# A change to a kernel

A Trainium2 kernel in raw Bass. Each change is traced through the code before it is run; then its result is given, and at the end why.

## The inputs

From the reference program:

~~~python
kernel_name = 'mk_perceiver_d1_seqx_r8_b33bd4'
~~~

The reference program's inputs, by name, type and shape:

~~~text
x: float32 [4, 128, 128]
ctx_1024: float32 [4, 2048, 128]
L0_xattn_w_q: float32 [128, 1024]
L0_xattn_w_k: float32 [128, 1024]
L0_xattn_w_v: float32 [128, 1024]
L0_xattn_w_o: float32 [1024, 128]
L0_attn_W_Q: float32 [8, 128, 16]
L0_attn_W_K: float32 [8, 128, 16]
L0_attn_W_V: float32 [8, 128, 16]
L0_attn_W_G: float32 [128, 128]
L0_attn_W_O: float32 [128, 128]
L0_attn_gn_weight: float32 [128]
L0_attn_gn_bias: float32 [128]
L0_ffn_q_nw: float32 [255, 128]
L0_ffn_q_nb: float32 [255]
L0_ffn_q_w1: float32 [256, 128, 16]
L0_ffn_q_b1: float32 [256, 16]
L0_ffn_q_w2: float32 [256, 16, 128]
L0_ffn_q_b2: float32 [256, 128]
L0_ffn_k_nw: float32 [255, 128]
L0_ffn_k_nb: float32 [255]
L0_ffn_k_w1: float32 [256, 128, 16]
L0_ffn_k_b1: float32 [256, 16]
L0_ffn_k_w2: float32 [256, 16, 128]
L0_ffn_k_b2: float32 [256, 128]
L0_ffn_v_nw: float32 [255, 128]
L0_ffn_v_nb: float32 [255]
L0_ffn_v_w1: float32 [256, 128, 16]
L0_ffn_v_b1: float32 [256, 16]
L0_ffn_v_w2: float32 [256, 16, 128]
L0_ffn_v_b2: float32 [256, 128]
L0_ffn_f_nw: float32 [255, 128]
L0_ffn_f_nb: float32 [255]
L0_ffn_f_w1: float32 [256, 128, 16]
L0_ffn_f_b1: float32 [256, 16]
L0_ffn_f_w2: float32 [256, 16, 128]
L0_ffn_f_b2: float32 [256, 128]
~~~

## The kernel

This version passes the check below. Parts that the changes do not touch are left out, as marked.

~~~python
import concourse.bass as bass
from concourse import mybir
from contextlib import ExitStack
F32 = mybir.dt.float32
F32R = mybir.dt.float32r
BF16 = mybir.dt.bfloat16
I32 = mybir.dt.int32
ALU = mybir.AluOpType
ACT = mybir.ActivationFunctionType
AXX = mybir.AxisListType.X
P = 128
D = 128
B = 4
NK = 2048
H, DH = 16, 64
HEADS = B * H
PAIRS = HEADS // 2
PPB = H // 2
KT = NK // P
CH = 4
KPC = KT // CH
RH, RE = 8, 16
LEAVES, NODES, DEPTH, LW = 256, 255, 8, 16
NCH = LEAVES // P
W1 = D * LW
UP_ROW = W1 + LW
DOWN_ROW = W1 + D
EPS = 1e-5
QSCALE = DH ** -0.5
FSCALE = D ** -0.5
PE_AT = dict(of="PE", xn1_t=42, qk=43, vg=44, score0=45, score1=46, yv=47, gated_t=50, wo=51, xf_t=53,
             logits=54, logits_v=56, paths=55, path_v=57, qk_t=67, att=67.5, attp_t=69, attv=70, y_t=71, logits_f=72,
             path_f=73)
ACT_AT = dict(of="ACT", xn1_t=43, vg=45, square=48, gated_t=51, xf_t=54, down0=62, down1=64, down2=66, qk_t=67,
              att=68, attp_t=69, y_t=71, gelu=82, down3=84)
DVE_AT = dict(of="DVE", x1=41, xn1=42, rope=44, silu=45, decay0=46, decay1=47, norm=49, x2=52, xf=53, turns=55, turns_v=57, pick=56,
              pick_v=58, hid0=60, hid1=62, hid2=64, out0=65, out1=66, attmax=68, y=71, turns_f=72,
              pick_f=74, hid3=81)
POOL_AT = dict(of="Pool", root1=41, rope=44, mask_q=44, gate=49, root2=52, gather_up01=56, gather_up2=58,
# ... lines 40 to 42 left out
BEFORE_LAST_AT = {
    ("PE", "qk_t"): 72, ("PE", "att"): 73, ("PE", "attp_t"): 75, ("PE", "attv"): 76, ("PE", "y_t"): 77,
    ("PE", "logits_f"): 78, ("PE", "path_f"): 79,
    ("ACT", "qk_t"): 73, ("ACT", "att"): 74, ("ACT", "attp_t"): 75, ("ACT", "y_t"): 77, ("ACT", "gelu"): 90,
    ("ACT", "down3"): 92,
    ("DVE", "attmax"): 74, ("DVE", "y"): 76, ("DVE", "turns_f"): 79, ("DVE", "pick_f"): 80, ("DVE", "hid3"): 89,
    ("Pool", "res"): 80, ("Pool", "gather3"): 80, ("Pool", "up3"): 88, ("Pool", "weigh3"): 93, ("Pool", "fold3"): 93,
    ("Pool", "out3"): 93,
}
LAST_AT = {
    ("PE", "vg"): 43, ("DVE", "silu"): 48, ("PE", "logits_v"): 54, ("PE", "path_v"): 55, ("DVE", "turns_v"): 55, ("DVE", "pick_v"): 56,
    ("Pool", "gather_up2"): 56, ("Pool", "gather_down01"): 57, ("Pool", "gather_down2"): 57,
    ("Pool", "up1"): 59, ("Pool", "up2"): 59, ("Pool", "up3"): 75, ("Pool", "weigh3"): 78,
    ("DVE", "out2"): 68, ("DVE", "out3"): 82,
}
LAST = max(int(u) for t in (PE_AT, ACT_AT, DVE_AT, POOL_AT) for u in t.values() if u != t["of"])
SLOTS = H * (B - 1) + LAST // 2 + 1
def steps_at(table, slot, place):
    moved = {B - 2: BEFORE_LAST_AT, B - 1: LAST_AT}
    out = []
    for b in range(B):
        own = {k: u for (engine, k), u in moved.get(b, {}).items() if engine == table["of"]}
        out += [(k, b) for k, u in (table | own).items() if k != "of" and 2 * H * b + u == 2 * slot + place]
    return out
def shares(b, t):
    if b == B - 1:
        return (11, 10, 0) if t < 3 else (8, 5, 6)
    return LW, LW // 2, 0
def query_pair(slot):
    return (slot + 2) // 2 if slot % 2 == 0 and (slot + 2) // 2 < PAIRS else None
def o_pair(slot):
    return (slot - 5) // 2 if slot % 2 and 0 <= (slot - 5) // 2 < PAIRS else None
def wqk_pair(slot):
    return (slot + 3) // 2 if slot % 2 and (slot + 3) // 2 < PPB else None
def ring_items(slot):
    out = [("T", slot - 2, g) for g in range(CH)] if 0 <= slot - 2 < HEADS else []
    if any(pair(slot) is not None for pair in (query_pair, o_pair, wqk_pair)):
        out.append(("X", slot, 0))
    return out
VALUE_PE = {2: "turn0", 4: "join0", 6: "turn1", 8: "join1", 10: "turn2", 12: "join2", 14: "turn3", 16: "join3"}
BIAS_SLOT, WAYS_SLOT = 18, 20
RING, BY_DVE, BY_ACT = {}, {}, {}
# ... lines 85 to 91 left out
RING_ORDER = list(RING)
def program(nc, x, ctx_rows, ctx_t, wq_t, wk_t, w_v, w_o, w_small, xpos, decay, head_mask, gn_wb, node_w,
            node_b, up_rows, down_rows, leaf_ids, ident_in, out):
    es = ExitStack()
    with es:
        def sb(name, shape, dt=F32):
            return es.enter_context(nc.sbuf_tensor(name, shape, dt))
        def pb(name, shape):
            return es.enter_context(nc.psum_tensor(name, shape, F32))
        def sem(name):
            return es.enter_context(nc.semaphore(name))
# ... lines 103 to 119 left out
        ident = sb("ident", [P, P])
# ... lines 121 to 158 left out
        def by_head(w):
            return w.rearrange("(h p) d -> p h d", p=DH)
        def by_key_tile(chunk):
            return chunk.rearrange("p (k d) -> p k d", d=D)
        def up_rows_at(b, t):
            return leaf[(0, 1, 4, 0 if b == B - 1 else 2)[t]][:, 0:UP_ROW]
        def down_rows_at(b, t):
            if b == B - 1 and t < 3:
                return (prob_room[:, 0:DOWN_ROW], w_room[:, 0, :], w_room[:, 1, :])[t]
            return leaf[(2, 3, 1, 1 if b == B - 1 else 3)[t]][:]
        hid = sb("hid", [P, 4, LW])
        tree = sb("tree", [P, 4, D])
        done = tree[:, 3, :]
        att_nm, att_sum, att_r = sb("att_nm", [P, 1]), sb("att_sum", [P, 1]), sb("att_r", [P, 1])
        normed = [xn1_sb[:]] * (B - 1) + [stage[:, 0, 2 * P:3 * P]]
        transposed = [tr_sb[:]] * (B - 1) + [stage[:, 0, 0:2 * P].rearrange("p (a b) -> p a b", a=2)]
        res = sb("res", [P, D])
        ps_s = pb("ps_s", [P, NK])
        ps_ring = pb("ps_ring", [P, 2, 512])
        ps_av = pb("ps_av", [P, 512])
        ps_m = pb("ps_m", [P, 512])
        ps_rest = [ps_m[:]] * (B - 1) + [ps_s[:, 0:512]]
        xf_ps, y_ps, hid_ps = ps_av[:, 0:D], ps_av[:, D:2 * D], ps_ring[:, 0, 0:4 * LW].rearrange("p (t l) -> p t l", t=4)
        def logits_at(b, t):
            if b == B - 1 and t == 2:
                return ps_s[:, 512:512 + NCH * P]
            return ps_rest[b][:, LEAVES * (t % 2):LEAVES * (t % 2 + 1)]
        def paths_at(b, t):
            if b == B - 1 and t < 3:
                return ps_s[:, 1024 + LEAVES * t:1024 + LEAVES * (t + 1)]
            o = LEAVES * (0, 1, 1, 0)[t]
            return ps_rest[b][:, o:o + LEAVES]
        names = """
            ld_x ld_wqk ld_st0 ld_st1 ld_st2 ld_st3 ld_wvo ld_rest got_up0 got_up1 got_up2
            got_up3 got_down0 got_down1 got_down2 got_down3 ct_hi_ready c_hi_ready stored
            var_ready rstd_ready xn_ready xnt_done xnt_ready ld_wqk_rest wqk_done wqk_ready
            q0_done q0_ready ct_split c_split s_done negmax_ready exp_done ring_filled ring_free
            ring_taken roped root_ready gain_ready scaled ysq_ready wv_centred qmask_last hi_done av_done av_taken dve_link pool_link wv_turned wvt_ready wvo_done wvo_ready xn1_ready xn1t_done
            xn1t_ready gatedt_ready xft_ready qkt_ready apt_ready yt_ready qk_done qk_copied
            qkx_ready qmask_ready vg_done v_ready eg_ready silu_ready rsum_ready sc_done
            sm_ready y_done gated_ready gatedt_done wo_done xf_ready xft_done lg_done turned
            walked picked nb_turned nb_ready ways_built tally_ready ways_turned ways_ready up_ready hid_ready h_ready h_last relu_done xf_copied res_ready v_out_ready gelu_done weighed down_ready leaf_taken ff_pre
            xl_ready idx_ready qkt_done at_done nm_ready ap_ready apt_done yv_done y_ready
            yt_done out_ready""".split()
        S = {n: sem(n) for n in names}
        block = es.enter_context(nc.Block())
        def part(pair, kt):
            return (0, kt) if kt < KT // 2 else (1 + pair % 2, kt - KT // 2)
        def h_done(b, t):
            if t == 3:
                return S["gelu_done"], b + 1
            return (S["h_last"], t + 1) if b == B - 1 else (S["h_ready"], 3 * b + t + 1)
        def variances(b, i):
            return 2 + 3 * b + i
        def vg_at(b):
            return ps_s[:, 512:1024] if b == B - 1 else ps_m[:]
        def score_at(b, second):
            return ps_s[:, 1024 + 512 * second:1536 + 512 * second] if b == B - 1 else ps_m[:]
        def y_at(b):
            return ps_av[:, 0:P] if b == B - 1 else ps_m[:, 0:P]
        def masked_queries(engine, second):
            hs = slice(4 * second, 4 * second + 4)
            q = qk_x[:, 0:1, :].to_broadcast([P, 4, P])
            own_rows = hmask[:, hs].rearrange("p (h o) -> p h o", o=1).to_broadcast([P, 4, P])
            return engine.tensor_tensor(qmask[:, hs, :], q, own_rows, ALU.mult)
        def store(sp, b):
            sp.wait_ge(S["out_ready"], b + 1)
            sp.dma_start(out[b], done).then_inc(S["stored"], 16)
        @block.sync
        def _(sp):
            def load_ct(i):
                b, c = i // CH, i % CH
                if b:
                    sp.wait_ge(S["c_split"], CH * (b - 1) + c + 1)
                sp.dma_start(stage[:, c, :], ctx_t[b, :, 512 * c:512 * (c + 1)]).then_inc(S[f"ld_st{c}"], 16)
            def load_c(i):
                b, c = i // CH, i % CH
                sp.wait_ge(S["ct_split"], i + 1)
                rows = ctx_rows[b, 512 * c:512 * (c + 1), :]
                sp.dma_start(by_key_tile(stage[:, c, :]), rows.rearrange("(k p) d -> p k d", p=P))\
                    .then_inc(S[f"ld_st{c}"], 16)
            sp.dma_start(x_sb[:], x.rearrange("b p d -> p b d")).then_inc(S["ld_x"], 16)
            for c in range(CH):
                load_ct(c)
            sp.dma_start(wq_rows[:, 4:H, :], by_head(wq_t)[:, 4:H, :]).then_inc(S["ld_wqk_rest"], 16)
            sp.dma_start(wk_rows[:, 4:H, :], by_head(wk_t)[:, 4:H, :]).then_inc(S["ld_wqk_rest"], 16)
            sp.dma_start(wv, w_v).then_inc(S["ld_wvo"], 16)
            sp.dma_start(wo, by_head(w_o)).then_inc(S["ld_wvo"], 16)
            sp.dma_start(wsm[:], w_small).then_inc(S["ld_rest"], 16)
            sp.dma_start(xp[:], xpos).then_inc(S["ld_rest"], 16)
            sp.dma_start(dec[:], decay).then_inc(S["ld_rest"], 16)
            sp.dma_start(hmask[:], head_mask).then_inc(S["ld_rest"], 16)
            sp.dma_start(gn[:], gn_wb.partition_broadcast(P)).then_inc(S["ld_rest"], 16)
            sp.dma_start(nw[:, :, 0:NODES], node_w).then_inc(S["ld_rest"], 16)
            sp.dma_start(nb_rows[:, 0:NODES], node_b).then_inc(S["ld_rest"], 16)
            sp.dma_start(lid[:], leaf_ids.partition_broadcast(P)).then_inc(S["ld_rest"], 16)
            for c in range(CH):
                load_c(c)
            for b in range(B):
                if b + 1 < B:
                    for c in range(CH):
                        load_ct(CH * (b + 1) + c)
                    for c in range(CH):
                        load_c(CH * (b + 1) + c)
                if b >= 1:
                    store(sp, b - 1)
            store(sp, B - 1)
            sp.wait_ge(S["stored"], 16 * B)
        @block.tensor
        def _(pe):
            def mm(o, l, r, start=True, stop=True):
                return nc.tensor.matmul(o, l, r, start=start, stop=stop)
            def ring_slot(item):
                i = RING[item]
                if i >= 2:
                    before = RING_ORDER[i - 2]
                    if before in BY_DVE:
                        pe.wait_ge(S["ring_free"], BY_DVE[before])
                    if before in BY_ACT:
                        pe.wait_ge(S["ring_taken"], BY_ACT[before])
                return ps_ring[:, i % 2, :]
            def node_logits(b, t, x_t):
                o = logits_at(b, t)
                for c in range(NCH):
                    last = mm(o[:, P * c:P * (c + 1)], nw[:, t, P * c:P * (c + 1)], x_t)
                return last
            def tree_paths(b, t):
                for c in range(NCH):
                    last = mm(paths_at(b, t), right[:, t % 3, c, :], ways[:, c, :], c == 0, c == NCH - 1)
                return last
            def turn_ways():
                pe.wait_ge(S["nb_ready"], 1)
                pe.wait_ge(S["tally_ready"], 1)
                for c in range(NCH):
                    for half_no in range(NCH):
                        at = P * (NCH * c + half_no)
                        last = nc.tensor.transpose(ps_m[:, at:at + P], way_t[:, half_no, P * c:P * (c + 1)], ident[:])
                last.then_inc(S["ways_turned"], 1)
            def turn_biases():
                pe.wait_ge(S["ld_rest"], 16 * 8)
                pe.wait_ge(S["wvo_ready"], 4)
                pe.wait_ge(S["ways_built"], 1)
                for c in range(NCH):
                    last = nc.tensor.transpose(ps_m[:, 4 * c:4 * c + 4], nb_rows[:, P * c:P * (c + 1)], ident[0:4, 0:4])
                last.then_inc(S["nb_turned"], 1)
            def rest(k, b):
                m, tr, xn1 = ps_rest[b], transposed[b], normed[b]
                if k == "xn1_t":
# ... lines 307 to 310 left out
                    else:
                        pe.wait_ge(S["picked"], 4 * b)
                    pe.wait_ge(S["xn1_ready"], b + 1)
                    nc.tensor.transpose(m[:, P:2 * P], xn1, ident[:]).then_inc(S["xn1t_done"], 1)
                elif k == "qk":
# ... lines 316 to 349 left out
                elif k == "wo":
                    pe.wait_ge(S["gatedt_ready"], b + 1)
                    mm(m[:, 2 * P:3 * P], tr[:, 1, :], wsm[:, 6, :]).then_inc(S["wo_done"], 1)
                elif k == "xf_t":
                    pe.wait_ge(S["xf_ready"], b + 1)
                    nc.tensor.transpose(m[:, 0:P], xf[:], ident[:]).then_inc(S["xft_done"], 1)
                elif k == "logits":
                    pe.wait_ge(S["xft_ready"], b + 1)
# ... lines 358 to 367 left out
                elif k == "path_v":
                    pe.wait_ge(S["turned"], 3 * b + 2)
                    tree_paths(b, 2).then_inc(S["walked"], 1)
                elif k == "path_f":
                    pe.wait_ge(S["turned"], 3 * b + 3)
                    tree_paths(b, 3).then_inc(S["walked"], 1)
                elif k == "qk_t":
                    pe.wait_ge(S["leaf_taken"], 2 * b + 2)
                    pe.wait_ge(S["picked"], 4 * b + 3)
                    nc.tensor.transpose(m[:, 0:P], tree[:, 0, :], ident[:])
                    nc.tensor.transpose(m[:, P:2 * P], tree[:, 1, :], ident[:]).then_inc(S["qkt_done"], 1)
                elif k == "att":
                    pe.wait_ge(S["qkt_ready"], b + 1)
                    mm(m[:, 2 * P:3 * P], tr[:, 0, :], tr[:, 1, :]).then_inc(S["at_done"], 1)
                elif k == "attp_t":
                    pe.wait_ge(S["ap_ready"], b + 1)
                    nc.tensor.transpose(m[:, 3 * P:4 * P], xn1, ident[:]).then_inc(S["apt_done"], 1)
                elif k == "attv":
                    pe.wait_ge(S["apt_ready"], b + 1)
                    pe.wait_ge(S["v_out_ready"], b + 1)
                    mm(m[:, 0:P], tr[:, 0, :], tree[:, 2, :]).then_inc(S["yv_done"], 1)
                elif k == "y_t":
                    pe.wait_ge(S["y_ready"], b + 1)
                    nc.tensor.transpose(m[:, P:2 * P], y[:], ident[:]).then_inc(S["yt_done"], 1)
                elif k == "logits_f":
                    pe.wait_ge(S["yt_ready"], b + 1)
# ... lines 394 to 411 left out
            def transposes(n, g):
                pe.wait_ge(S["exp_done"], 2 * n + g // 2 + 1)
                o = ring_slot(("T", n, g))
                for i in range(KPC):
                    k = (KPC * g + i) * P
                    last = nc.tensor.transpose(o[:, i * P:(i + 1) * P], prob[:, n % 2, k:k + P], ident[:])
                last.then_inc(S["ring_filled"], 1)
# ... lines 419 to 432 left out
            def queries(pair, o):
                for j in range(2):
                    last = mm(o[:, j * P:(j + 1) * P], wqk[:, (2 * pair + j) % H, :], xn_t[:, pair // PPB, :])
                return last
            def wqk_products(pair, o):
                for j in range(2):
                    last = mm(o[:, j * D:(j + 1) * D], wq_rows[:, 2 * pair + j, :], wk_rows[:, 2 * pair + j, :])
                return last
# ... lines 441 to 467 left out
            for s in range(SLOTS):
# ... lines 469 to 492 left out
                if ("X", s, 0) in RING:
                    o = ring_slot(("X", s, 0))
                    if query_pair(s) is not None:
                        if 2 <= query_pair(s) < PPB:
                            pe.wait_ge(S["ring_taken"], BY_ACT[("X", s - 1, 0)])
                        last = queries(query_pair(s), o)
                    if wqk_pair(s) is not None:
                        pe.wait_ge(S["ld_wqk_rest"], 32)
                        last = wqk_products(wqk_pair(s), o[:, 2 * P:4 * P])
                    if o_pair(s) is not None:
                        pair = o_pair(s)
                        if pair % 2 == 0 and pair < PPB:
                            pe.wait_ge(S["wvo_ready"], pair // 2 + 1)
                        pe.wait_ge(S["av_taken"], pair + 1)
                        for j in range(2):
                            h = (2 * pair + j) % H
                            last = mm(o[:, j * P:(j + 1) * P], av_sb[:, j * P:(j + 1) * P], wvo[:, h, :])
                    last.then_inc(S["ring_filled"], 1)
                for k, b in steps_at(PE_AT, s, 1.5):
                    rest(k, b)
        @block.scalar
        def _(act):
            def rest(k, b):
                m, tr, xn1 = ps_rest[b], transposed[b], normed[b]
                if k == "xn1_t":
                    if b == B - 1:
                        act.wait_ge(S["c_split"], CH * B)
                    act.wait_ge(S["xn1t_done"], b + 1)
                    nc.scalar.copy(tr[:, 0, :], m[:, P:2 * P]).then_inc(S["xn1t_ready"], 1)
                elif k == "vg":
                    act.wait_ge(S["vg_done"], b + 1)
                    act.wait_ge(S["qkx_ready"], b + 1)
                    o = vg_at(b)
                    nc.scalar.copy(v_sb[:], o[:, 0:P]).then_inc(S["v_ready"], 1)
                    nc.scalar.copy(gate, o[:, P:2 * P])
                    nc.scalar.activation(silu[:], o[:, P:2 * P], ACT.Exp, scale=-1.0).then_inc(S["eg_ready"], 1)
                elif k == "square":
                    act.wait_ge(S["y_done"], b + 1)
                    nc.scalar.square(ysq, y_at(b)).then_inc(S["ysq_ready"], 1)
                elif k == "gated_t":
                    act.wait_ge(S["gatedt_done"], b + 1)
                    nc.scalar.copy(tr[:, 1, :], m[:, P:2 * P]).then_inc(S["gatedt_ready"], 1)
                elif k == "xf_t":
                    act.wait_ge(S["xft_done"], b + 1)
                    nc.scalar.copy(tr[:, 0, :], m[:, 0:P]).then_inc(S["xft_ready"], 1)
                    if b == B - 1:
                        nc.scalar.copy(xf_ps, xf[:]).then_inc(S["xf_copied"], 1)
                elif k == "qk_t":
                    act.wait_ge(S["qkt_done"], b + 1)
                    nc.scalar.copy(tr.rearrange("p a b -> p (a b)"), m[:, 0:2 * P])\
                        .then_inc(S["qkt_ready"], 1)
                elif k == "att":
                    act.wait_ge(S["nm_ready"], b + 1)
                    nc.scalar.activation(xn1, m[:, 2 * P:3 * P], ACT.Exp, bias=att_nm[:], scale=FSCALE,
                                         accum_out=att_sum[:]).then_inc(S["ap_ready"], 1)
                elif k == "attp_t":
                    act.wait_ge(S["apt_done"], b + 1)
                    nc.scalar.copy(tr[:, 0, :], m[:, 3 * P:4 * P]).then_inc(S["apt_ready"], 1)
                elif k == "y_t":
                    act.wait_ge(S["yt_done"], b + 1)
                    nc.scalar.copy(tr[:, 1, :], m[:, P:2 * P]).then_inc(S["yt_ready"], 1)
                    if b == B - 1:
                        nc.scalar.copy(y_ps, y[:]).then_inc(S["xf_copied"], 1)
                elif k == "gelu":
                    if b < B - 1:
                        act.wait_ge(S["hid_ready"], 4 * b + 4)
                    else:
                        act.wait_ge(S["ff_pre"], 1)
                    nc.scalar.activation(hid[:, 3, :], hid[:, 3, :], ACT.Gelu).then_inc(S["gelu_done"], 1)
            def down_part(b, t, second):
                if not second:
                    act.wait_ge(*h_done(b, t))
                    act.wait_ge(S[f"got_down{t}"], 16 * (b + 1))
                w, n = down_rows_at(b, t), shares(b, t)[1]
                for l in range(n // 4, n) if second else range(n // 4):
                    last = nc.scalar.activation(w[:, D * l:D * (l + 1)], w[:, D * l:D * (l + 1)], ACT.Copy,
                                                scale=hid[:, t, l:l + 1])
                if second:
                    last.then_inc(S["weighed"], 1)
            def upper_ct(i):
                b, c = i // CH, i % CH
                act.wait_ge(S[f"ld_st{c}"], 16 * (2 * b + 1))
                if b:
                    act.wait_ge(S["s_done"], CH * (H * b - 1) + c + 1)
                nc.scalar.copy(ct_hi[:, 512 * c:512 * (c + 1)], stage[:, c, :]).then_inc(S["ct_hi_ready"], 1)
            def upper_c(i):
                b, c = i // CH, i % CH
                act.wait_ge(S[f"ld_st{c}"], 16 * (2 * b + 2))
                if b:
                    act.wait_ge(S["av_done"], 2 * PPB * b - 1 + c // 2)
                nc.scalar.copy(c_hi[:, KPC * c:KPC * (c + 1), :], by_key_tile(stage[:, c, :]))\
                    .then_inc(S["c_hi_ready"], 1)
            act.dma_start(wq_rows[:, 0:4, :], by_head(wq_t)[:, 0:4, :]).then_inc(S["ld_wqk"], 16)
            act.dma_start(wk_rows[:, 0:4, :], by_head(wk_t)[:, 0:4, :]).then_inc(S["ld_wqk"], 16)
            act.dma_start(ident[:], ident_in).then_inc(S["ld_wqk"], 16)
            def wqk_scaled(first, count, src):
                return nc.scalar.activation(wqk[:, first:first + count, :], src.rearrange("p (h d) -> p h d", d=D),
                                            ACT.Copy, scale=QSCALE)
            def value_copy(k):
                i = int(k[4])
                if k[:4] == "turn":
                    act.wait_ge(S["wv_turned"], i + 1)
                    nc.scalar.copy(wv_t.rearrange("p h n -> p (h n)"), ps_m[0:DH, :])\
                        .then_inc(S["wvt_ready"], 1)
                else:
                    act.wait_ge(S["wvo_done"], i + 1)
                    nc.scalar.copy(wvo[:, 4 * i:4 * i + 4, :].rearrange("p h n -> p (h n)"), ps_m[:])\
                        .then_inc(S["wvo_ready"], 1)
# ... lines 601 to 670 left out
        def _(dve):
            links = [0]
            his = [0]
            def link(ins):
                links[0] += 1
                ins.then_inc(S["dve_link"], 1)
                dve.wait_ge(S["dve_link"], links[0])
            def tt(o, a, b_, op):
                return nc.vector.tensor_tensor(o, a, b_, op)
            def statistics(src):
                link(nc.vector.bn_stats(st6[:, 0, :], src))
                link(nc.vector.bn_aggr(mv[:, 0, :], st6[:, 0, :]))
            def normalised(dst, src, column):
                return nc.vector.tensor_scalar(dst, src, mv[:, 0, 0:1], rstd[:, column:column + 1],
                                               ALU.subtract, ALU.mult)
            def turns(b, t, count, m):
                lg = m.rearrange("p (t c n) -> p t c n", t=count, c=NCH)
                o, bias = right[:, t % 3:t % 3 + count], nb[:].rearrange("p c (t o) -> p t c o", o=1)[:, t:t + count]
                return tt(o, bias.to_broadcast([P, count, NCH, P]), lg, ALU.is_lt)
            def pick(b, t):
                dve.wait_ge(S["walked"], 3 * b + max(t, 1))
                return nc.vector.scalar_tensor_tensor(hit[:, t % 3], paths_at(b, t), -0.5, lid[:].rearrange("p e k -> p (e k)"),
                                                      ALU.is_gt, ALU.mult, accum_out=chosen[:, t:t + 1])\
                    .then_inc(S["picked"], 1)
            def hidden_layer(b, t):
                rows = up_rows_at(b, t)
                w = rows[:, 0:W1].rearrange("p (l d) -> p l d", l=LW)
                n = shares(b, t)[0]
                if b < B - 1:
                    dve.wait_ge(S["up_ready"], 4 * b + t + 1)
                    nc.vector.reduce_sum(hid[:, t, :], w, axis=AXX).then_inc(S["hid_ready"], 1)
                    return
                src = (xf_ps if t < 3 else y_ps).rearrange("p (o d) -> p o d", o=1).to_broadcast([P, LW - n, D])
                dve.wait_ge(S[f"got_up{t}"], 16 * (b + 1))
                dve.wait_ge(S["xf_copied"], 1 + t // 3)
                link(tt(w[:, n:LW, :], w[:, n:LW, :], src, ALU.mult))
                links[0] += 1
                nc.vector.reduce_sum(hid_ps[:, t, n:LW], w[:, n:LW, :], axis=AXX).then_inc(S["dve_link"], 1)
                dve.wait_ge(S["up_ready"], 4 * b + t + 1)
                link(nc.vector.reduce_sum(hid_ps[:, t, 0:n], w[:, 0:n, :], axis=AXX))
                if t < 3:
                    link(tt(hid_ps[:, t, :], hid_ps[:, t, :], rows[:, W1:UP_ROW], ALU.add))
                    nc.vector.tensor_scalar_max(hid[:, t, :], hid_ps[:, t, :], 0.0).then_inc(S["h_last"], 1)
                else:
                    tt(hid[:, t, :], hid_ps[:, t, :], rows[:, W1:UP_ROW], ALU.add).then_inc(S["ff_pre"], 1)
            def leaf_output(b, t, o, done_sem):
                rows = down_rows_at(b, t)
                own = shares(b, t)[2]
                if own:
                    dve.wait_ge(S[f"got_down{t}"], 16 * (b + 1))
                    dve.wait_ge(*h_done(b, t))
                    w = rows[:, D * (LW - own):W1].rearrange("p (l d) -> p l d", d=D)
                    h = hid[:, t, LW - own:LW].rearrange("p (l o) -> p l o", o=1).to_broadcast([P, own, D])
                    link(tt(w, w, h, ALU.mult))
                dve.wait_ge(S["weighed"], 4 * b + t + 1)
                dve.wait_ge(S["down_ready"], 2 * b + t + 1)
                first = 0 if b == B - 1 else LW // 2
                by_channel = rows[:, D * first:DOWN_ROW].rearrange("p (l d) -> p d l", d=D)
                nc.vector.reduce_sum(o, by_channel, axis=AXX).then_inc(done_sem, 1)
            def groups(ap):
                return ap.rearrange("p (h v) -> p h v", h=RH)
            def rest(k, b):
                m, tr, xn1 = ps_rest[b], transposed[b], normed[b]
# ... lines 734 to 737 left out
                elif k == "xn1":
                    dve.wait_ge(S["root_ready"], 3 * b + 1)
                    if b == B - 1:
                        dve.wait_ge(S["c_split"], CH * B)
                    normalised(xn1, x_sb[:, b, :], 0).then_inc(S["xn1_ready"], 1)
                elif k == "rope":
                    dve.wait_ge(S["qk_done"], b + 1)
                    roped = tt(qk_ab[:].rearrange("p a b -> p (a b)"), m, xp[:].rearrange("p a b -> p (a b)"), ALU.mult)
                    roped.then_inc(S["roped"], 1)
                    if b == B - 1:
                        dve.wait_ge(S["roped"], b + 1)
                        tt(qk_x[:], qk_a, qk_b, ALU.add).then_inc(S["qkx_ready"], 1)
                        dve.wait_ge(S["qkx_ready"], b + 1)
                        masked_queries(nc.vector, 0).then_inc(S["qmask_last"], 1)
# ... lines 752 to 782 left out
                elif k == "xf":
                    dve.wait_ge(S["root_ready"], 3 * b + 3)
                    normalised(xf[:], x2[:], 2).then_inc(S["xf_ready"], 1)
                elif k == "turns":
# ... lines 787 to 798 left out
                    pick(b, 2)
                elif k == "pick_f":
                    pick(b, 3)
                elif k[:3] == "hid":
                    hidden_layer(b, int(k[3]))
                elif k in ("out0", "out1", "out2"):
                    leaf_output(b, int(k[3]), tree[:, int(k[3]), :], S["v_out_ready" if k == "out2" else "leaf_taken"])
                elif k == "attmax":
                    dve.wait_ge(S["at_done"], b + 1)
                    link(nc.vector.reduce_max(att_nm[:], m[:, 2 * P:3 * P], axis=AXX))
                    nc.vector.tensor_scalar_mul(att_nm[:], att_nm[:], -FSCALE).then_inc(S["nm_ready"], 1)
                elif k == "y":
                    dve.wait_ge(S["ap_ready"], b + 1)
                    link(nc.vector.reciprocal(att_r[:], att_sum[:]))
                    dve.wait_ge(S["yv_done"], b + 1)
                    nc.vector.scalar_tensor_tensor(y[:], m[:, 0:P], att_r[:], xf[:], ALU.mult, ALU.add)\
                        .then_inc(S["y_ready"], 1)
                elif k == "out3":
                    if b >= 1:
                        dve.wait_ge(S["stored"], 16 * b)
                    leaf_output(b, 3, done, S["out_ready"])
            dve.wait_ge(S["ld_x"], 16)
            for t in range(B):
                links[0] += 1
                nc.vector.bn_stats(st6[:, t, :], x_sb[:, t, :]).then_inc(S["dve_link"], 1)
            dve.wait_ge(S["dve_link"], links[0])
            for t in range(B):
                links[0] += 1
                nc.vector.bn_aggr(mv[:, t, :], st6[:, t, :]).then_inc(S["dve_link"], 1)
            dve.wait_ge(S["dve_link"], links[0])
            nc.vector.tensor_scalar_add(var[:, 0:B], mv[:, :, 1], EPS).then_inc(S["var_ready"], 1)
            dve.wait_ge(S["rstd_ready"], 1)
# ... lines 831 to 833 left out
            last.then_inc(S["xn_ready"], 1)
            dve.wait_ge(S["hi_done"], 1)
            tt(q_lo[:, 0, :], ps_m[:, 0:2 * P], q_hi[:, 0, :].bitcast(F32), ALU.subtract).then_inc(S["q0_ready"], 1)
            his[0] = 1
            def lower(n, g):
                i = RING[("T", n, g)]
                his[0] += 1
                dve.wait_ge(S["hi_done"], his[0])
                pp, row = part(n // 2, KPC * g)
                at = (slice(None), pp, slice(row, row + KPC), slice(P * (n % 2), P * (n % 2 + 1)))
                tt(pt_lo[at], ps_ring[:, i % 2, :].rearrange("p (k q) -> p k q", k=KPC), pt_hi[at].bitcast(F32),
                   ALU.subtract).then_inc(S["ring_free"], 1)
            def max_half(n, e):
                dve.wait_ge(S["s_done"], CH * n + 2 * e + 2)
                links[0] += 1
                nc.vector.reduce_max(chunk_max[:, n % 2, e:e + 1], ps_s[:, 1024 * e:1024 * (e + 1)], axis=AXX)\
                    .then_inc(S["dve_link"], 1)
            def centre_values():
                dve.wait_ge(S["ld_rest"], 16 * 8)
                w = wsm[:, 4, :]
                link(nc.vector.reduce_sum(gsq[:], groups(w), axis=AXX))
                link(nc.vector.tensor_scalar_mul(gsq[:], gsq[:], 1.0 / RE))
                mean = gsq[:].rearrange("p (h o) -> p h o", o=1).to_broadcast([P, RH, RE])
                link(tt(groups(w), groups(w), mean, ALU.subtract))
                nc.vector.tensor_scalar_mul(gn[:, 0, :], gn[:, 0, :], RE ** 0.5).then_inc(S["wv_centred"], 1)
            def tally_ways():
                dve.wait_ge(S["ways_built"], 1)
                link(nc.vector.reduce_sum(tally, way_t[:, :, 0:NODES], axis=AXX))
                nc.vector.tensor_scalar(way_t[:, :, NODES], tally, -0.5, -0.5 * DEPTH, ALU.mult, ALU.add)\
                    .then_inc(S["tally_ready"], 1)
# ... lines 864 to 911 left out
        def _(pool):
            links = [0]
            def link(ins):
                links[0] += 1
                ins.then_inc(S["pool_link"], 1)
                pool.wait_ge(S["pool_link"], links[0])
            def root(column, n, src, sign=-1):
                return nc.gpsimd.tensor_tensor(rstd[:, column:column + n], src, half[:, int(sign > 0), 0:n], ALU.pow)
            def split_ct(i):
                c = i % CH
                o = slice(512 * c, 512 * (c + 1))
                pool.wait_ge(S["ct_hi_ready"], i + 1)
                nc.gpsimd.tensor_tensor(ct_lo[:, o], stage[:, i % CH, :], ct_hi[:, o].bitcast(F32), ALU.subtract)\
                    .then_inc(S["ct_split"], 1)
            def split_c(i):
                c = i % CH
                o = slice(KPC * c, KPC * (c + 1))
                pool.wait_ge(S["c_hi_ready"], i + 1)
                nc.gpsimd.tensor_tensor(c_lo[:, o, :], by_key_tile(stage[:, c, :]), c_hi[:, o, :].bitcast(F32),
                                        ALU.subtract)\
                    .then_inc(S["c_split"], 1)
            def gather_up(b, t):
                nc.gpsimd.indirect_dma_start(
                    out=up_rows_at(b, t), out_offset=None, in_=up_rows[t],
                    in_offset=bass.IndirectOffsetOnAxis(ap=idx[:, t:t + 1], axis=0),
                ).then_inc(S[f"got_up{t}"], 16)
            def gather_down(b, t):
                nc.gpsimd.indirect_dma_start(
                    out=down_rows_at(b, t), out_offset=None, in_=down_rows[t],
                    in_offset=bass.IndirectOffsetOnAxis(ap=idx[:, t:t + 1], axis=0),
                ).then_inc(S[f"got_down{t}"], 16)
# ... lines 943 to 955 left out
            def relu(b, t):
                pool.wait_ge(S["hid_ready"], 4 * b + t + 1)
                nc.gpsimd.tensor_scalar_max(hid[:, t, :], hid[:, t, :], 0.0).then_inc(S["h_ready"], 1)
            def weigh(b, t):
                _, lo, others = shares(b, t)
                hi = LW - others
                pool.wait_ge(*h_done(b, t))
                pool.wait_ge(S[f"got_down{t}"], 16 * (b + 1))
                rows = down_rows_at(b, t)
                w = rows[:, D * lo:D * hi].rearrange("p (l d) -> p l d", d=D)
                h = hid[:, t, lo:hi].rearrange("p (l o) -> p l o", o=1).to_broadcast([P, hi - lo, D])
                weighed = nc.gpsimd.tensor_tensor(w, w, h, ALU.mult)
                if t == 3:
                    links[0] += 1
                    weighed.then_inc(S["pool_link"], 1)
                    pool.wait_ge(S["res_ready"], b + 1)
                    weighed = nc.gpsimd.tensor_tensor(rows[:, W1:DOWN_ROW], rows[:, W1:DOWN_ROW], res[:], ALU.add)
                    if b < B - 1:
                        link(weighed)
                if b == B - 1:
                    weighed.then_inc(S["down_ready"], 1)
                elif t < 3:
                    link(weighed)
            def fold(b, t):
                rows = down_rows_at(b, t)
                pool.wait_ge(S["weighed"], 4 * b + t + 1)
                folded = nc.gpsimd.tensor_tensor(rows[:, W1 // 2:W1], rows[:, W1 // 2:W1], rows[:, 0:W1 // 2], ALU.add)
                if t < 2:
                    folded.then_inc(S["down_ready"], 1)
                else:
                    link(folded)
            def deep_fold(b, t):
                rows = down_rows_at(b, t)
                if t == 3 and b >= 1:
                    pool.wait_ge(S["stored"], 16 * b)
                for n in (W1 // 4, W1 // 8):
                    link(nc.gpsimd.tensor_tensor(rows[:, W1 - n:W1], rows[:, W1 - n:W1], rows[:, W1 - 2 * n:W1 - n],
                                                 ALU.add))
                link(nc.gpsimd.tensor_tensor(rows[:, W1 - D:W1], rows[:, W1 - D:W1], rows[:, W1 - 2 * D:W1 - D], ALU.add))
                o, done_sem = (tree[:, 2, :], S["v_out_ready"]) if t == 2 else (done, S["out_ready"])
                nc.gpsimd.tensor_tensor(o, rows[:, W1 - D:W1], rows[:, W1:DOWN_ROW], ALU.add).then_inc(done_sem, 1)
            def gather(b, t):
                pool.wait_ge(S["picked"], 4 * b + t + 1)
                nc.gpsimd.tensor_copy(idx[:, t:t + 1], chosen[:, t:t + 1]).then_inc(S["idx_ready"], 1)
                pool.wait_ge(S["idx_ready"], 4 * b + t + 1)
                gather_up(b, t)
# ... lines 1002 to 1069 left out
                    nc.gpsimd.tensor_tensor(res[:], y[:], x2[:], ALU.add).then_inc(S["res_ready"], 1)
# ... lines 1071 to 1110 left out
def _xpos_tables(np):
# ... lines 1112 to 1119 left out
    sign = np.tile(np.array([-1.0, 1.0], f), half)
    out = []
    for trig, sg in ((cos, None), (sin, sign)):
        for sc in (scale, (f(1.0) / scale).astype(f)):
            t = np.repeat((trig * sc).astype(f), 2, axis=-1)
            t = t if sg is None else t * sg[None, :]
            out.append(np.tile(t.T, (RH, 1)))
    return np.ascontiguousarray(np.stack(out, 1).astype(f))
def _decay(np):
    f = np.float32
    lo, hi = np.log(1.0 / 32.0), np.log(1.0 / 512.0)
    gam = (f(1.0) - np.exp(np.linspace(lo, hi, RH).astype(f)).astype(f)).astype(f)
    n, m = np.arange(P)[None, :], np.arange(P)[:, None]
    e = (n - m).astype(f)[None] * np.log(gam).astype(f)[:, None, None]
    d = np.where((n >= m)[None], np.exp(np.minimum(e, 0)), 0.0).astype(f)
    return np.ascontiguousarray(d.transpose(1, 0, 2))
def kernel(**inputs):
# ... lines 1137 to 1146 left out
    def rows(t, n):
        w = g[f"L0_ffn_{t}_w{n}"]
        w = (w.transpose(0, 2, 1) if n == 1 else w).reshape(LEAVES, W1)
        return np.concatenate([w, g[f"L0_ffn_{t}_b{n}"]], 1)
# ... lines 1151 to 1173 left out
    ap = {k[:-5]: nc.dram_tensor(k, v.shape, mb.dt.from_np(v.dtype), kind="ExternalInput").ap()
          for k, v in arrays.items()}
    out = nc.dram_tensor("out_dram", (B, P, D), mb.dt.float32, kind="ExternalOutput").ap()
# ... lines 1177 to 1181 left out
~~~

## The check

Each version is built for the chip and then run in the instruction-level simulator with its race detector on. The run must end, and the outputs must be finite and agree with the reference within bounds. A version can fail by a data race, a semaphore race, a deadlock, NaN or inf, wrong values, a read of memory that it has not written, or a refusal by the build. The simulator fills memory that was never written with NaN and refuses most reads of bytes that still belong to an earlier tile. The race detector takes semaphore waits and drains, with what follows from them, as order. Queue order serves between TensorE's matmuls and transposes, except in the row-tile case below; on another engine it does not order a compute instruction's write after an earlier compute instruction's read, whatever the distance. It also counts as data races, when nothing orders them, two engines on one PSUM bank and 32-partition quadrant, reads included; two matmuls from different row tiles of one tiling mode into one bank and quadrant; and two Pool instructions in which different Q7 cores both read or both write the same 16 partitions, the cores being counted from each operand's start partition. A wait on an engine's compute instruction covers its earlier compute instructions. Most reads of SBUF or PSUM bytes last written under another tensor's name are refused, padding included.

## Change 1, to the kernel above

~~~diff
--- before.py
+++ after.py
@@ -46,14 +46,19 @@
     ("ACT", "qk_t"): 73, ("ACT", "att"): 74, ("ACT", "attp_t"): 75, ("ACT", "y_t"): 77, ("ACT", "gelu"): 90,
     ("ACT", "down3"): 92,
     ("DVE", "attmax"): 74, ("DVE", "y"): 76, ("DVE", "turns_f"): 79, ("DVE", "pick_f"): 80, ("DVE", "hid3"): 89,
-    ("Pool", "res"): 80, ("Pool", "gather3"): 80, ("Pool", "up3"): 88, ("Pool", "weigh3"): 93, ("Pool", "fold3"): 93,
-    ("Pool", "out3"): 93,
+    ("Pool", "res"): 80, ("Pool", "gather3"): 80, ("Pool", "up3"): 88, ("Pool", "weigh3"): 99, ("Pool", "fold3"): 99,
+    ("Pool", "out3"): 99,
 }
 LAST_AT = {
     ("PE", "vg"): 43, ("DVE", "silu"): 48, ("PE", "logits_v"): 54, ("PE", "path_v"): 55, ("DVE", "turns_v"): 55, ("DVE", "pick_v"): 56,
-    ("Pool", "gather_up2"): 56, ("Pool", "gather_down01"): 57, ("Pool", "gather_down2"): 57,
-    ("Pool", "up1"): 59, ("Pool", "up2"): 59, ("Pool", "up3"): 75, ("Pool", "weigh3"): 78,
-    ("DVE", "out2"): 68, ("DVE", "out3"): 82,
+    ("Pool", "gather_up2"): 57, ("Pool", "gather_down01"): 56, ("Pool", "gather_down2"): 57,
+    ("Pool", "up1"): 59, ("Pool", "weigh0"): 60, ("Pool", "weigh1"): 61, ("Pool", "up2"): 62, ("Pool", "weigh2"): 66,
+    ("Pool", "up3"): 75, ("Pool", "weigh3"): 78,
+    ("PE", "sum0"): 64, ("PE", "sum1"): 64, ("PE", "att"): 66, ("PE", "attp_t"): 67, ("PE", "sum2"): 68,
+    ("PE", "attv"): 69, ("PE", "sum3"): 80,
+    ("ACT", "qk_t"): 65, ("ACT", "att"): 66, ("ACT", "attp_t"): 67, ("ACT", "v_copy"): 68, ("ACT", "gelu"): 80, ("ACT", "down3"): 82, ("ACT", "out_copy"): 83,
+    ("DVE", "out0"): 63, ("DVE", "out1"): 64, ("DVE", "hid2"): 65, ("DVE", "attmax"): 66, ("DVE", "out2"): 67,
+    ("DVE", "out3"): 82,
 }
 LAST = max(int(u) for t in (PE_AT, ACT_AT, DVE_AT, POOL_AT) for u in t.values() if u != t["of"])
 SLOTS = H * (B - 1) + LAST // 2 + 1
@@ -66,7 +71,7 @@
     return out
 def shares(b, t):
     if b == B - 1:
-        return (11, 10, 0) if t < 3 else (8, 5, 6)
+        return (11, 12, 0) if t < 3 else (8, 8, 4)
     return LW, LW // 2, 0
 def query_pair(slot):
     return (slot + 2) // 2 if slot % 2 == 0 and (slot + 2) // 2 < PAIRS else None
@@ -168,11 +173,11 @@
             return leaf[(2, 3, 1, 1 if b == B - 1 else 3)[t]][:]
         hid = sb("hid", [P, 4, LW])
         tree = sb("tree", [P, 4, D])
-        done = tree[:, 3, :]
         att_nm, att_sum, att_r = sb("att_nm", [P, 1]), sb("att_sum", [P, 1]), sb("att_r", [P, 1])
         normed = [xn1_sb[:]] * (B - 1) + [stage[:, 0, 2 * P:3 * P]]
         transposed = [tr_sb[:]] * (B - 1) + [stage[:, 0, 0:2 * P].rearrange("p (a b) -> p a b", a=2)]
         res = sb("res", [P, D])
+        done = tree[:, 3, :]
         ps_s = pb("ps_s", [P, NK])
         ps_ring = pb("ps_ring", [P, 2, 512])
         ps_av = pb("ps_av", [P, 512])
@@ -183,6 +188,9 @@
             if b == B - 1 and t == 2:
                 return ps_s[:, 512:512 + NCH * P]
             return ps_rest[b][:, LEAVES * (t % 2):LEAVES * (t % 2 + 1)]
+        def sum_at(t):
+            o = (0, P, 512, 1024)[t]
+            return ps_s[:, o:o + P]
         def paths_at(b, t):
             if b == B - 1 and t < 3:
                 return ps_s[:, 1024 + LEAVES * t:1024 + LEAVES * (t + 1)]
@@ -193,7 +201,7 @@
             got_up3 got_down0 got_down1 got_down2 got_down3 ct_hi_ready c_hi_ready stored
             var_ready rstd_ready xn_ready xnt_done xnt_ready ld_wqk_rest wqk_done wqk_ready
             q0_done q0_ready ct_split c_split s_done negmax_ready exp_done ring_filled ring_free
-            ring_taken roped root_ready gain_ready scaled ysq_ready wv_centred qmask_last hi_done av_done av_taken dve_link pool_link wv_turned wvt_ready wvo_done wvo_ready xn1_ready xn1t_done
+            ring_taken block_ready part_ready sum_done v_copied roped root_ready gain_ready scaled ysq_ready wv_centred qmask_last hi_done av_done av_taken dve_link pool_link wv_turned wvt_ready wvo_done wvo_ready xn1_ready xn1t_done
             xn1t_ready gatedt_ready xft_ready qkt_ready apt_ready yt_ready qk_done qk_copied
             qkx_ready qmask_ready vg_done v_ready eg_ready silu_ready rsum_ready sc_done
             sm_ready y_done gated_ready gatedt_done wo_done xf_ready xft_done lg_done turned
@@ -286,6 +294,19 @@
                 for c in range(NCH):
                     last = mm(paths_at(b, t), right[:, t % 3, c, :], ways[:, c, :], c == 0, c == NCH - 1)
                 return last
+            def leaf_sum(t):
+                rows, n = down_rows_at(B - 1, t), shares(B - 1, t)[1]
+                o = sum_at(t)
+                def add(block, first=False, last=False):
+                    return mm(o, block, ident[:], first, last) if t < 2 else mm(o, ident[:], block, first, last)
+                if t == 3:
+                    pe.wait_ge(S["res_ready"], B)
+                    add(res[:], True)
+                for l in range(n):
+                    pe.wait_ge(S["block_ready"], 12 * t + l + 1)
+                    add(rows[:, D * l:D * (l + 1)], t < 3 and l == 0)
+                pe.wait_ge(S["part_ready"], t + 1)
+                add(tree[:, t, :], False, True).then_inc(S["sum_done"], 1)
             def turn_ways():
                 pe.wait_ge(S["nb_ready"], 1)
                 pe.wait_ge(S["tally_ready"], 1)
@@ -371,7 +392,9 @@
                 elif k == "path_f":
                     pe.wait_ge(S["turned"], 3 * b + 3)
                     tree_paths(b, 3).then_inc(S["walked"], 1)
-                elif k == "qk_t":
+                elif k[:3] == "sum":
+                    leaf_sum(int(k[3]))
+                elif k == "qk_t" and b < B - 1:
                     pe.wait_ge(S["leaf_taken"], 2 * b + 2)
                     pe.wait_ge(S["picked"], 4 * b + 3)
                     nc.tensor.transpose(m[:, 0:P], tree[:, 0, :], ident[:])
@@ -384,7 +407,7 @@
                     nc.tensor.transpose(m[:, 3 * P:4 * P], xn1, ident[:]).then_inc(S["apt_done"], 1)
                 elif k == "attv":
                     pe.wait_ge(S["apt_ready"], b + 1)
-                    pe.wait_ge(S["v_out_ready"], b + 1)
+                    pe.wait_ge(S["v_out_ready" if b < B - 1 else "v_copied"], b + 1 if b < B - 1 else 1)
                     mm(m[:, 0:P], tr[:, 0, :], tree[:, 2, :]).then_inc(S["yv_done"], 1)
                 elif k == "y_t":
                     pe.wait_ge(S["y_ready"], b + 1)
@@ -514,7 +537,13 @@
         def _(act):
             def rest(k, b):
                 m, tr, xn1 = ps_rest[b], transposed[b], normed[b]
-                if k == "xn1_t":
+                if k == "v_copy":
+                    act.wait_ge(S["sum_done"], 3)
+                    nc.scalar.copy(tree[:, 2, :], sum_at(2)).then_inc(S["v_copied"], 1)
+                elif k == "out_copy":
+                    act.wait_ge(S["sum_done"], 4)
+                    nc.scalar.copy(done, sum_at(3)).then_inc(S["out_ready"], 1)
+                elif k == "xn1_t":
                     if b == B - 1:
                         act.wait_ge(S["c_split"], CH * B)
                     act.wait_ge(S["xn1t_done"], b + 1)
@@ -538,7 +567,10 @@
                     if b == B - 1:
                         nc.scalar.copy(xf_ps, xf[:]).then_inc(S["xf_copied"], 1)
                 elif k == "qk_t":
-                    act.wait_ge(S["qkt_done"], b + 1)
+                    if b == B - 1:
+                        act.wait_ge(S["sum_done"], 2)
+                    else:
+                        act.wait_ge(S["qkt_done"], b + 1)
                     nc.scalar.copy(tr.rearrange("p a b -> p (a b)"), m[:, 0:2 * P])\
                         .then_inc(S["qkt_ready"], 1)
                 elif k == "att":
@@ -567,7 +599,9 @@
                 for l in range(n // 4, n) if second else range(n // 4):
                     last = nc.scalar.activation(w[:, D * l:D * (l + 1)], w[:, D * l:D * (l + 1)], ACT.Copy,
                                                 scale=hid[:, t, l:l + 1])
-                if second:
+                    if b == B - 1:
+                        last.then_inc(S["block_ready"], 1)
+                if second and b < B - 1:
                     last.then_inc(S["weighed"], 1)
             def upper_ct(i):
                 b, c = i // CH, i % CH
@@ -716,15 +750,16 @@
             def leaf_output(b, t, o, done_sem):
                 rows = down_rows_at(b, t)
                 own = shares(b, t)[2]
+                if b < B - 1:
+                    dve.wait_ge(S["weighed"], 4 * b + t + 1)
                 if own:
                     dve.wait_ge(S[f"got_down{t}"], 16 * (b + 1))
                     dve.wait_ge(*h_done(b, t))
                     w = rows[:, D * (LW - own):W1].rearrange("p (l d) -> p l d", d=D)
                     h = hid[:, t, LW - own:LW].rearrange("p (l o) -> p l o", o=1).to_broadcast([P, own, D])
                     link(tt(w, w, h, ALU.mult))
-                dve.wait_ge(S["weighed"], 4 * b + t + 1)
                 dve.wait_ge(S["down_ready"], 2 * b + t + 1)
-                first = 0 if b == B - 1 else LW // 2
+                first = shares(b, t)[1]
                 by_channel = rows[:, D * first:DOWN_ROW].rearrange("p (l d) -> p d l", d=D)
                 nc.vector.reduce_sum(o, by_channel, axis=AXX).then_inc(done_sem, 1)
             def groups(ap):
@@ -802,7 +837,7 @@
                 elif k[:3] == "hid":
                     hidden_layer(b, int(k[3]))
                 elif k in ("out0", "out1", "out2"):
-                    leaf_output(b, int(k[3]), tree[:, int(k[3]), :], S["v_out_ready" if k == "out2" else "leaf_taken"])
+                    leaf_output(b, int(k[3]), tree[:, int(k[3]), :], S["part_ready" if b == B - 1 else "leaf_taken"])
                 elif k == "attmax":
                     dve.wait_ge(S["at_done"], b + 1)
                     link(nc.vector.reduce_max(att_nm[:], m[:, 2 * P:3 * P], axis=AXX))
@@ -814,9 +849,8 @@
                     nc.vector.scalar_tensor_tensor(y[:], m[:, 0:P], att_r[:], xf[:], ALU.mult, ALU.add)\
                         .then_inc(S["y_ready"], 1)
                 elif k == "out3":
-                    if b >= 1:
-                        dve.wait_ge(S["stored"], 16 * b)
-                    leaf_output(b, 3, done, S["out_ready"])
+                    dve.wait_ge(S["stored"], 16 * b)
+                    leaf_output(b, 3, tree[:, 3, :], S["part_ready"])
             dve.wait_ge(S["ld_x"], 16)
             for t in range(B):
                 links[0] += 1
@@ -965,13 +999,12 @@
                 w = rows[:, D * lo:D * hi].rearrange("p (l d) -> p l d", d=D)
                 h = hid[:, t, lo:hi].rearrange("p (l o) -> p l o", o=1).to_broadcast([P, hi - lo, D])
                 weighed = nc.gpsimd.tensor_tensor(w, w, h, ALU.mult)
-                if t == 3:
+                if t == 3 and b < B - 1:
                     links[0] += 1
                     weighed.then_inc(S["pool_link"], 1)
                     pool.wait_ge(S["res_ready"], b + 1)
                     weighed = nc.gpsimd.tensor_tensor(rows[:, W1:DOWN_ROW], rows[:, W1:DOWN_ROW], res[:], ALU.add)
-                    if b < B - 1:
-                        link(weighed)
+                    link(weighed)
                 if b == B - 1:
                     weighed.then_inc(S["down_ready"], 1)
                 elif t < 3:
~~~

### Trace

1. Hunks in order.
 - Batch 2's Pool weigh3, fold3 and out3 move from 93 to 99.
 - LAST_AT adds PE sum0..sum3, ACT v_copy and out_copy, and moves several last-batch steps.
 - `shares` becomes (11,12,0), and (8,8,4) for t=3.
 - `done` is defined later.
 - `sum_at` names ps_s columns 0, 128, 512 and 1024.
 - Semaphores block_ready, part_ready, sum_done and v_copied are added.
 - `leaf_sum` is new on PE; PE qk_t is dropped for b=3; attv waits on v_copied.
 - ACT gains two copies, and its qk_t waits on sum_done 2.
 - `down_part` increments per block.
 - `leaf_output` drops the weighed wait for b=3 and starts at `shares(b, t)[1]`.
 - out0..out3 of b=3 signal part_ready, and out3 writes tree[:,3,:].
 - Pool no longer adds res for b=3.

2. Block cover. For t<3, ACT does blocks 0..11 and Pool 12..15 (`rows[:, D * lo:D * hi]`, lo=12, hi=16). DVE reduces from block 12 through DOWN_ROW: four blocks and the bias. PE adds blocks 0..11 and the partial. For t=3, ACT does 0..7, Pool 8..11, DVE 12..15; the reduction covers 8..15 and the bias, and PE adds 0..7, the partial and res. Every term appears once, res included, since Pool's add is now under `b < B - 1`. For b<3 the new `first` is 8, equal to the old LW // 2.

3. block_ready counts. ACT issues t=0, 1, 2, 3 with 12, 12, 12 and 8 increments: 1..12, 13..24, 25..36, 37..44. PE waits `12 * t + l + 1`: t=1, l=0 waits 13; t=2, l=11 waits 36; t=3, l=7 waits 44. These match, and only ACT increments.

4. Orientation. For t<2, `mm(o, block, ident[:], ...)` gives block.T @ I, the transposed block, which replaces the dropped transposes. Columns 0:128 and 128:256 are exactly what ACT's qk_t copies from `m[:, 0:2 * P]`, ps_rest[3] being ps_s[:, 0:512]. For t>=2, `ident` is stationary and the block comes out unturned, as attv and the output need. The operands lie in SBUF, the output in PSUM, 128 columns, one bank.

5. Start flags. t<3 starts at l==0; t=3 starts with res, and its blocks pass `t < 3 and l == 0`, False. sum0 and sum1 share bank 0. Does sum1's start clear sum0's bits? It does, over the whole bank by the Trainium skill's PSUM page, but sum0 has already issued its last matmul and keeps its data. No other PE instruction comes between the matmuls of a group.

6. Bank conflicts. sum0 first waits block_ready 1, which follows h_last 1 from DVE hid0, hence the earlier DVE turns of bank 0; ACT's xf_t read is earlier on ACT. qk_t waits sum_done 2; PE att waits qkt_ready. attp_t waits ap_ready, after attmax and ACT's read. sum2 uses bank 1, whose earlier readers (ACT vg, DVE turns_v) lie behind block_ready 25. While ACT reads columns 3P:4P of bank 0 or DVE works there, sum2 stays in bank 1. attv waits apt_ready and v_copied. sum3 uses bank 2 behind res_ready 4; the picks reading it are long done. ACT reads it after sum_done 4.

7. tree. DVE writes tree[:,2,:] as a partial, PE reads it in sum2, and ACT rewrites it after `act.wait_ge(S["sum_done"], 3)`; attv reads after v_copied. The batch 2 attv read is ordered before DVE by batch 2's yv_done wait in "y". tree[:,3,:] is also `done`: DVE waits `stored` 48 before writing it, PE reads, ACT overwrites after sum_done 4. That chain orders batch 2's store too.

8. out_ready is raised by Pool for b<3 and by ACT for b=3. Can ACT's increment meet the wait for 3? No: ACT waits sum_done 4, PE waits part_ready 4, DVE waits stored 48, and that store waited out_ready 3.

9. down_ready. Batches 0..2 give two each, 6 in all; b=3 gives 7..10 from weigh0..weigh3, and DVE waits 2*3+t+1 = 7..10. Batch 2's fold3 has t=3 and goes through `link`, so its move adds no increment.

10. Pool moves. Batch 2's weigh3 lands at 64+99 = 163, which is 67 in the last batch, after weigh2 at 66. It still reads res of batch 2. Could batch 3's res overwrite it first? Batch 3's res needs y, on DVE at 71, so it can hardly sit before 67; its table entry is left out. leaf[3], batch 2's down rows, is not among batch 3's buffers (leaf 0, 1, 4, prob_room, w_room). hid[:,3,:] is rewritten by hid3 at 81; that write needs ff inputs gathered by Pool after 67. gather_down01 at 56 comes after gather_up01 at 56 in table order; its guard on the destination is left out.

11. Deadlock walk. DVE: hid0, hid1, out0 (63), out1 (64), hid2 (65), attmax (66), out2 (67). Pool: up1, weigh0, weigh1 (needs hid1, which needs up1), up2, weigh2 (needs hid2). PE sum0 and sum1 need out1 and down1; ACT qk_t (65) comes after down1 (64). attmax needs att, which needs qk_t. sum2 needs out2 and down2 (66); v_copy is at 68, out_copy at 83 after down3 at 82. No cycle on these numbers, if the second half of a down step is issued before the copy that needs it. If it runs one place later, down1's falls at 65 beside qk_t and down3's at 83 beside out_copy; the loop deciding this is left out. Table order puts down1 ahead of qk_t, and out_copy after down3.

12. Range. LAST is at least 84, so slots reach 90 and places to 85; out_copy at 83 is reached. PE qk_t of b=3 matches no printed branch and issues nothing; qkt_done 4 has no printed waiter left. `weighed` for b=3 has no printed waiter either: leaf_output waits only for b<3.

13. New names. The matmul reads of prob_room and w_room rows follow ACT's writes under the same names. The declarations of those rooms are left out; ACT, Pool and DVE already treat them as plain float data.

14. Weighing. No printed fault appears. The riskiest new access is ACT's reuse of tree[:,3,:] and tree[:,2,:] over DVE partials, closed by the sum_done 4 and 3 waits. The remaining risk is the hidden ACT order of down halves against qk_t and out_copy, which would give a deadlock. The forecast is that the version passes.

Verdict before the run: it passes the check (chance of passing: 75 in 100).

### Result

The version passed the check. It also gave the right result on a Trainium2 chip.

## Why change 1 passed

A near version deadlocked:

~~~text
DeadlockException: Deadlock detected!
simulate(): machine quiescent with 41 timeline(s) still parked — deadlock:
  Core 0: PE waits for ACT, ACT waits for PE.
  Core 0: PE is stuck at I-4921 (Matmult, kerne
~~~

From that version to this one:

~~~diff
--- before.py
+++ after.py
@@ -57,5 +57,5 @@
     ("PE", "sum0"): 64, ("PE", "sum1"): 64, ("PE", "att"): 66, ("PE", "attp_t"): 67, ("PE", "sum2"): 68,
     ("PE", "attv"): 69, ("PE", "sum3"): 80,
-    ("ACT", "qk_t"): 65, ("ACT", "att"): 66, ("ACT", "attp_t"): 67, ("ACT", "v_copy"): 68, ("ACT", "out_copy"): 83,
+    ("ACT", "qk_t"): 65, ("ACT", "att"): 66, ("ACT", "attp_t"): 67, ("ACT", "v_copy"): 68, ("ACT", "gelu"): 80, ("ACT", "down3"): 82, ("ACT", "out_copy"): 83,
     ("DVE", "out0"): 63, ("DVE", "out1"): 64, ("DVE", "hid2"): 65, ("DVE", "attmax"): 66, ("DVE", "out2"): 67,
     ("DVE", "out3"): 82,
~~~

One place that is easy to break is the new ring between ACT and PE in the last batch. ACT's `out_copy` waits `act.wait_ge(S["sum_done"], 4)`. That increment comes from PE's `leaf_sum(3)`, which first waits `S["block_ready"], 12 * t + l + 1`, that is 37 to 44. Only ACT's t=3 `down_part` raises those values. ACT takes its steps in issue order, so every t=3 block must be issued before `out_copy`; this rule comes from the code.

The line that keeps it is `("ACT", "gelu"): 80, ("ACT", "down3"): 82, ("ACT", "out_copy"): 83`. By `2 * H * b + u == 2 * slot + place`, `down3` falls at 96+82=178 (slot 89, place 0) and `out_copy` at 179 (slot 89, place 1).

The near version lacked the two overrides, so `ACT_AT` gave `gelu=82` and `down3=84`. `out_copy` then stood at 179, ahead of `down3` at 180. ACT waited for `sum_done` 4 while PE waited for block 37. The message says "PE waits for ACT, ACT waits for PE", with PE stuck at I-4921, a Matmult: likely the first block matmul of `sum3`, though the message does not name the semaphore. `gelu` must also precede `down3`, because `h_done` for t=3 is `gelu_done`; moving `down3` alone was not run.

The trace in hindsight. The forecast was right. Step 11 decided it, setting "out_copy is at 83 after down3 at 82", with step 3's counts of 12, 12, 12 and 8 reaching 44, which recount correctly.

Step 11 rested on the left-out loop that places the second half of a down step; the pass settles that all 44 blocks are issued before `out_copy`, and both `down1` halves before `qk_t`. Step 12's "no printed waiter" for `weighed` in b=3 rested on left-out Pool steps, since `fold` has a general wait on `weighed`; the pass shows that nothing blocks there. Step 10's order of `res` and step 13's room declarations also rested on left-out lines. Step 14 ranked the `tree` reuse first, yet named the order that the near version broke.

To carry over. When a step table gains a consumer on an engine that also produces its input through another engine, compare its number with the producer's number for that batch, defaults included; a producer left at its default after the consumer closes a ring of waits.
